# A change to a kernel

A Trainium2 kernel in Tile. Each change is traced through the code before it is run; then its result is given, and at the end why.

## The kernel

This version passes the check below. Parts that the changes do not touch are left out, as marked.

~~~python
from contextlib import ExitStack
import concourse.bass as bass
import concourse.tile as tile
from concourse import mybir
from concourse.masks import make_identity
from concourse._compat import with_exitstack
F32 = mybir.dt.float32
I32 = mybir.dt.int32
AF = mybir.ActivationFunctionType
ALU = mybir.AluOpType
AX = mybir.AxisListType
PSUM = bass.MemoryType.PSUM
DRAM = bass.MemoryType.DRAM
SLOPE = 0.2
LOG_EPS = 1e-8
EPS = 1e-5
BIG = 1e38
DROP = -1e30
@with_exitstack
def gnn_stack(ctx: ExitStack, tc: tile.TileContext, x, adj, w_qv_t, a, w_out_t, src, dst,
              w1, w2, w3, l2_w, l2_bias, l3_w1_t, l3_b1, l3_g1, l3_be1, l3_w2_t, l3_b2, l3_g2, l3_be2, out):
    nc = tc.nc
    B, N, D = x.shape
    H, DH = a.shape
    E = src.shape[0]
    P = 128
    assert N == P and D == 2 * P and E == 4 * P and H * DH == D and DH == 64
    NE = E // P
    DC = D // P
    QB = 4
    NQ = B // QB
    R = QB * H
# ... lines 33 to 35 left out
    K3 = F3 // P
    const = ctx.enter_context(tc.tile_pool(name="const", bufs=1))
    dram = ctx.enter_context(tc.tile_pool(name="dram", bufs=1, space=DRAM))
    psum = ctx.enter_context(tc.tile_pool(name="psum", bufs=8, space=PSUM))
    def ctile(shape, name, dtype=F32, pool=const):
        return pool.tile(shape, dtype, tag=name, name=name)
    def ps(name):
        return psum.tile([P, 512], F32, tag="ps", name=name)
    x3_dram = [ctile([P, QB * D], f"x3d{q}", pool=dram) for q in range(NQ)]
    z_dram = [ctile([P, K3 * QB * N], f"zd{q}", pool=dram) for q in range(NQ)]
# ... lines 46 to 55 left out
    w2t = ctile([P, K3, D], "l3w2")
    sc1, sh1 = ctile([P, K3], "sc1"), ctile([P, K3], "sh1")
    sc2, sh2 = ctile([P, DC], "sc2"), ctile([P, DC], "sh2")
    bn_t = ctile([P, 8, 4], "bn_t")
    zpool = ctx.enter_context(tc.tile_pool(name="zpool", bufs=1))
    kept = {}
    def batch_norm(stats, c, vecs, scale, shift, slot):
        b, gamma, beta = (vecs[:, i, c:c + 1] for i in range(3))
        t = bn_t[:, slot]
        nc.vector.bn_aggr(t[:, 0:2], stats[:, c].rearrange("p q s -> p (q s)"))
        nc.scalar.activation(t[:, 2:3], t[:, 1:2], AF.Sqrt, bias=eps)
        nc.vector.tensor_scalar(t[:, 3:4], t[:, 0:1], b, b, op0=ALU.add, op1=ALU.subtract)
        nc.vector.reciprocal(t[:, 2:3], t[:, 2:3])
        nc.vector.tensor_mul(scale[:, c:c + 1], gamma, t[:, 2:3])
        nc.vector.scalar_tensor_tensor(shift[:, c:c + 1], t[:, 3:4], scale[:, c:c + 1], beta,
                                       op0=ALU.mult, op1=ALU.subtract, reverse1=True)
    def norm_stats(pool, r):
        n = r.shape[1]
        st = pool.tile([P, n, 6], F32, tag="ln_st", name="ln_st", bufs=3)
        mv = pool.tile([P, n, 2], F32, tag="ln_mv", name="ln_mv", bufs=3)
        for i in range(n):
            nc.vector.bn_stats(st[:, i, :], r[:, i, :])
        for i in range(n):
            nc.vector.bn_aggr(mv[:, i, :], st[:, i, :])
        return mv
    def norm_root(pool, mv):
        sd = pool.tile([P, mv.shape[1]], F32, tag="ln_sd", name="ln_sd", bufs=3)
        nc.scalar.activation(sd, mv[:, :, 1], AF.Sqrt, bias=eps)
        return sd
    def norm_apply(pool, r, mv, sd):
        n = r.shape[1]
        rs = pool.tile([P, n], F32, tag="ln_rs", name="ln_rs", bufs=3)
        nc.vector.reciprocal(rs, sd)
        for i in range(n):
            nc.vector.tensor_scalar(r[:, i, :], r[:, i, :], mv[:, i, 0:1], rs[:, i:i + 1],
                                    op0=ALU.subtract, op1=ALU.mult)
    def layer_norm(pool, r):
        mv = norm_stats(pool, r)
        norm_apply(pool, r, mv, norm_root(pool, mv))
    with ExitStack() as phase:
        cst = phase.enter_context(tc.tile_pool(name="cst", bufs=1))
        class Quad:
            pass
        quads = [Quad() for _ in range(NQ)]
        def cload(shape, name, ap, eng=None, dtype=F32, pool=cst):
            t = ctile(shape, name, dtype, pool)
            (eng or nc.sync).dma_start(t, ap)
            return t
        ws = phase.enter_context(tc.tile_pool(name="ws", bufs=2))
        wk = phase.enter_context(tc.tile_pool(name="wk", bufs=2))
        def load_x(q, tag="xr", bufs=3, pool=wk):
            t = pool.tile([P, QB, D], F32, tag=tag, name=f"{tag}{q}", bufs=bufs)
            nc.sync.dma_start(t, x[q * QB:(q + 1) * QB].rearrange("b n d -> n b d"))
            return t
        quads[0].xr = load_x(0)
# ... lines 111 to 125 left out
        def temp(name):
            return wk.tile([P, 512], F32, tag="t", name=name, bufs=6)
        def values_in(k, xg, copy=None):
            copy = copy or nc.vector.tensor_copy
            s = quads[k]
            s.xts = []
            for j in range(0, QB, 2):
                pt = ps("pt").rearrange("p (b c n) -> p b c n", b=2, c=DC)
                for t in range(2):
                    for c in range(DC):
                        nc.tensor.transpose(pt[:, t, c, :], xg[:, j + t, c * P:(c + 1) * P], ident)
                xt = temp("xt").rearrange("p (b c n) -> p b c n", b=2, c=DC)
                copy(xt, pt)
                s.xts.append(xt)
        def values(k, i, copy=None, queue=None):
            copy = copy or nc.vector.tensor_copy
            s = quads[k]
            if i == 0:
                s.qt = wk.tile([P, QB, D], F32, tag="xb", name=f"qt{k}", bufs=1)
                s.xv = ws.tile([P, QB, D], F32, tag="xv", name=f"xv{k}", bufs=3)
            pq = ps("pq")
            for c in range(DC):
                nc.tensor.matmul(pq, s.xts[i // 2][:, i % 2, c, :], wqv[:, c, :], start=(c == 0), stop=(c == DC - 1))
            nc.scalar.copy(s.qt[:, i, :], pq[:, :D])
            copy(s.xv[:, i, :], pq[:, D:])
            if i == QB - 1:
                s.qd = q_dram[k % 4]
                (queue or nc.sync).dma_start(s.qd, s.qt.rearrange("p b d -> p (b d)"))
        def gather(k, z=None):
            s = quads[k]
            s.z = z or [ws.tile([P, QB * D], F32, tag="zs", name=f"zs{k}_{c}", bufs=NE) for c in range(NE)]
            jobs = [(t, c) for t in range(2) for c in range(NE)]
            if k == 0:
                jobs = [(0, 0), (0, 1), (1, 0), (0, 2), (1, 1), (0, 3), (1, 2), (1, 3)]
            for t, c in jobs:
                idx, op = ((src_idx, ALU.bypass), (dst_idx, ALU.add))[t]
                nc.gpsimd.indirect_dma_start(out=s.z[c], out_offset=None, in_=s.qd,
                                             in_offset=bass.IndirectOffsetOnAxis(ap=idx[:, c:c + 1], axis=0),
                                             compute_op=op)
        def score(k, c):
            s = quads[k]
            if c == 0:
                s.es = ws.tile([P, NE, R], F32, tag="es", name=f"es{k}", bufs=1)
            z = s.z[c]
            nc.vector.scalar_tensor_tensor(z, z, SLOPE, z, op0=ALU.mult, op1=ALU.max)
            z3 = z.rearrange("p (b d) -> p b d", d=D)
            nc.vector.tensor_mul(z3, z3, a_bc.unsqueeze(1).to_broadcast([P, QB, D]))
            nc.vector.reduce_sum(s.es[:, c, :], z.rearrange("p (r d) -> p r d", d=DH), axis=AX.X)
            if c == NE - 1:
                nc.vector.tensor_add(s.es, s.es, log_col.unsqueeze(2).to_broadcast([P, NE, R]))
        def softmax_parts(k):
            s = quads[k]
            pe = ps("pe")
            for c in range(NE):
                nc.tensor.transpose(pe[:R, c * P:(c + 1) * P], s.es[:, c, :], ident)
            f = wk.tile([R, E], F32, tag="f", name="f", bufs=1)
            nc.vector.tensor_tensor_scan(f, reset_f, pe[:R, :], initial=0.0, op0=ALU.add, op1=ALU.max)
            yield
            m = wk.tile([R, E], F32, tag="m", name="m", bufs=1)
            nc.vector.tensor_tensor_scan(m[:, ::-1], reset_b[:, ::-1], f[:, ::-1], initial=0.0,
                                         op0=ALU.add, op1=ALU.max)
            yield
            e = wk.tile([R, E], F32, tag="e", name="e", bufs=1)
            nc.vector.tensor_sub(e, pe[:R, :], m)
            nc.scalar.activation(e, e, AF.Exp)
            yield
            nc.vector.tensor_tensor_scan(f, keep_f, e, initial=0.0, op0=ALU.mult, op1=ALU.add)
            yield
            nc.vector.tensor_tensor_scan(m[:, ::-1], keep_b[:, ::-1], f[:, ::-1], initial=0.0,
                                         op0=ALU.mult, op1=ALU.max)
            s.ex, s.den = e, m
        def attention(k):
            s = quads[k]
            pa = ps("pat")[:, :2 * NE * R].rearrange("p (s c r) -> p s c r", s=2, c=NE)
            for i, t in ((0, s.ex), (1, s.den)):
                for c in range(NE):
                    nc.tensor.transpose(pa[:, i, c, :], t[:, c * P:(c + 1) * P], ident[:R, :R])
            rden = wk.tile([P, NE, R], F32, tag="rden", name="rden", bufs=1)
            nc.vector.reciprocal(rden, pa[:, 1])
            s.at = wk.tile([P, NE, R], F32, tag="at", name="at", bufs=1)
            nc.vector.tensor_mul(s.at, rden, pa[:, 0])
        def scatter(k):
            s = quads[k]
            ad = att_dram[k % 2]
            for c in range(NE):
                nc.gpsimd.indirect_dma_start(out=ad, out_offset=bass.IndirectOffsetOnAxis(ap=att_idx[:, c:c + 1], axis=0),
                                             in_=s.at[:, c, :], in_offset=None)
            s.ad = wk.tile([P, N * R], F32, tag="ad", name=f"ad{k}", bufs=1)
            nc.sync.dma_start(s.ad, ad[:N * N, :].rearrange("(t s) r -> t (s r)", s=N))
        def by_row(k, j, copy=None):
            s = quads[k]
            if j == 0:
                s.adc = wk.tile([P, R, N], F32, tag="adc", name=f"adc{k}", bufs=1)
            (copy or nc.scalar.copy)(s.adc[:, j * H:(j + 1) * H, :],
                                     s.ad.rearrange("p (s r) -> p r s", r=R)[:, j * H:(j + 1) * H, :])
        def stage_a(k):
            s = quads[k]
            yts = []
            for j in range(0, QB, 2):
                py = ps("py").rearrange("p (b c n) -> p b c n", b=2, c=DC)
                for t in range(2):
                    for dc in range(DC):
                        for h in range(2):
                            r0 = (j + t) * H + dc * 2 + h
                            d0 = dc * P + h * DH
                            nc.tensor.matmul(py[h * DH:(h + 1) * DH, t, dc, :], s.xv[:, j + t, d0:d0 + DH], s.adc[:, r0, :],
                                             start=True, stop=True, tile_position=(0, h * DH))
                yt = temp("yt").rearrange("p (b c n) -> p b c n", b=2, c=DC)
                (nc.vector.tensor_copy if j else nc.scalar.copy)(yt, py)
                yts.append(yt)
            for j in range(0, QB, 2):
                po = ps("po").rearrange("p (b d) -> p b d", d=D)
                for t in range(2):
                    for dc in range(DC):
                        nc.tensor.matmul(po[:, t, :], yts[j // 2][:, t, dc, :], wo[:, dc, :],
                                         start=(dc == 0), stop=(dc == DC - 1))
                xj = s.xr[:, j:j + 2, :]
                nc.vector.tensor_add(xj, xj, po)
                layer_norm(wk, xj)
        def mix1(k, j):
            s = quads[k]
            pm = ps("pm").rearrange("p (b c n) -> p b c n", b=2, c=DC)
            for t in range(2):
                for dc in range(DC):
                    nc.tensor.matmul(pm[:, t, dc, :], s.xr[:, j + t, dc * P:(dc + 1) * P], wt_t,
                                     start=True, stop=True)
            mx = temp("mx").rearrange("p (b c n) -> p b c n", b=2, c=DC)
            nc.scalar.copy(mx, pm)
            if j == 0:
                s.mx = {}
                s.h1 = {}
                s.m2 = m2_tile()
            s.mx[j] = mx
        def first(k, i):
            s = quads[k]
            ph = ps("ph")
            for dc in range(DC):
                nc.tensor.matmul(ph, s.mx[i // 2 * 2][:, i % 2, dc, :], w1_sb[:, dc, :],
                                 start=(dc == 0), stop=(dc == DC - 1))
            h1 = temp("h1")
            nc.scalar.activation(h1, ph, AF.Relu)
            s.h1[i] = h1
        B11, B21, B22, T1, T2, T3, T4 = range(7)
        def m2_tile():
            return wk.tile([P, 7, 2, 2, N], F32, tag="m2", name="m2", bufs=1)
        def mix2(k, i):
            s = quads[k]
            pm = ps("pm2").rearrange("p (r c n) -> p r c n", r=2, n=N)
            for c in range(K1):
                nc.tensor.matmul(pm[:, c // 2, c % 2, :], s.h1[i][:, c * P:(c + 1) * P], wt_t, start=True, stop=True)
            m2 = [s.m2[:, t, :, i % 2, :] for t in range(7)]
            if i < 2:
                nc.vector.tensor_copy(s.m2[:, B11:B21 + 1, :, i, :], pm)
                return
            nc.scalar.copy(m2[B22], pm[:, 1])
            nc.vector.tensor_sub(m2[T1], pm[:, 0], m2[B11])
            nc.vector.tensor_sub(m2[T3], m2[B22], pm[:, 0])
            nc.vector.tensor_sub(m2[T2], m2[B22], m2[T1])
            nc.vector.tensor_sub(m2[T4], m2[B21], m2[T2])
        def second_sums():
            a11, a12 = w2_sb[:, :2, :512], w2_sb[:, 2:, :512]
            a21, a22 = w2_sb[:, :2, 512:], w2_sb[:, 2:, 512:]
            s1, s2, s4 = (w2_s[:, i] for i in range(3))
            nc.gpsimd.tensor_add(s1, a21, a22)
            nc.gpsimd.tensor_sub(s2, s1, a11)
            nc.gpsimd.tensor_sub(a21, a11, a21)
            nc.gpsimd.tensor_sub(s4, a12, s2)
            second.blocks = {"A11": a11, "A12": a12, "A22": a22, "S1": s1, "S2": s2, "S3": a21, "S4": s4}
        def second(k, between):
            s = quads[k]
            s.h2 = [wk.tile([P, 2, QB, N], F32, tag="h2", name=f"h2_{g}", bufs=4) for g in range(4)]
            y, z, x = [None] * 2, [None] * 2, [None] * 2
            p1, u2, u3 = [None] * 2, [None] * 2, [None] * 2
            def product(bank, g, blk_a, blk_b):
                new = bank[g] is None
                if new:
                    bank[g] = ps("ph2").rearrange("p (i b n) -> p i b n", i=2, b=2)
                wa = second.blocks[blk_a]
                for i in range(2):
                    f = (2 * g + i) * P
                    for c in range(2):
                        nc.tensor.matmul(bank[g][:, i].rearrange("p b n -> p (b n)"), wa[:, c, f:f + P],
                                         s.m2[:, blk_b, c].rearrange("p b n -> p (b n)"),
                                         start=new and i == 0 and c == 0, stop=i == 1 and c == 1,
                                         skip_group_check=True)
            def keep(to, g, name):
                to[g] = temp(name).rearrange("p (i b n) -> p i b n", i=2, b=2)
                nc.scalar.copy(to[g], y[g])
            def block(g, row, col):
                return s.h2[2 * row + g][:, :, 2 * col:2 * col + 2, :]
            def total(g, row, col, bank, kept_):
                nc.vector.tensor_add(block(g, row, col), bank[g], kept_[g])
            def relu(g, row, col, src_=None):
                h = block(g, row, col)
                nc.scalar.activation(h, h if src_ is None else src_, AF.Relu)
            def after(i):
                for f in between.get(i, ()):
                    f()
            product(y, 0, "A11", B11)
            keep(p1, 0, "p1")
            after(0)
            product(z, 0, "S1", T1)
            after(1)
            product(y, 1, "A11", B11)
            keep(p1, 1, "p1")
            after(2)
            product(y, 0, "S2", T2)
            keep(u2, 0, "u2")
            after(3)
            product(x, 0, "A12", B21)
            total(0, 0, 0, x, p1)
            after(4)
            product(y, 1, "S2", T2)
            keep(u2, 1, "u2")
            relu(0, 0, 0)
            after(5)
            product(y, 0, "S3", T3)
            keep(u3, 0, "u3")
            total(0, 1, 1, z, u3)
            after(6)
            product(z, 1, "S1", T1)
            relu(0, 1, 1)
            after(7)
            product(y, 1, "S3", T3)
            keep(u3, 1, "u3")
            total(1, 1, 1, z, u3)
            after(8)
            product(y, 0, "A22", T4)
            relu(0, 1, 0, y[0])
            relu(1, 1, 1)
            after(9)
            product(z, 0, "S4", B22)
            total(0, 0, 1, z, u2)
            after(10)
            product(y, 1, "A22", T4)
            relu(1, 1, 0, y[1])
            relu(0, 0, 1)
            after(11)
            product(x, 1, "A12", B21)
            total(1, 0, 0, x, p1)
            after(12)
            product(z, 1, "S4", B22)
            total(1, 0, 1, z, u2)
            relu(1, 0, 0)
            relu(1, 0, 1)
            after(13)
        def third(k, j, between=None):
            s = quads[k]
            p3 = ps("p3")
            for t in range(2):
                if t and between:
                    between()
                for f in range(K2):
                    nc.tensor.matmul(p3[:, t * D:(t + 1) * D], s.h2[f // 2][:, f % 2, j + t, :], w3_sb[:, f, :],
                                     start=(f == 0), stop=(f == K2 - 1))
            s3 = temp("s3")
            nc.scalar.copy(s3, p3)
            if j == 0:
                s.s3 = {}
            s.s3[j] = s3
        def third_mix(k, j):
            s = quads[k]
            po = ps("po1")
            nc.tensor.matmul(po, wt_t, s.s3[j], start=True, stop=True)
            xj = s.xr[:, j:j + 2, :]
            nc.vector.tensor_add(xj, xj, po.rearrange("p (b d) -> p b d", d=D))
            s.mv = norm_stats(wk, xj)
        def third_norm(k, j):
            s = quads[k]
            xj = s.xr[:, j:j + 2, :]
            norm_apply(wk, xj, s.mv, norm_root(wk, s.mv))
            if j == 0:
                s.xb = wk.tile([P, QB, D], F32, tag="xb", name=f"xb{k}", bufs=1)
            nc.gpsimd.tensor_add(s.xb[:, j:j + 2, :], xj, bias.unsqueeze(1).to_broadcast([P, 2, D]))
        def stage_e(k):
            s = quads[k]
            mss, po, pt = {}, None, None
            def mix(i):
                nonlocal pt
                ms = wk.tile([P, 3 * DC * N], F32, tag="ms", name="ms").rearrange("p (k c n) -> p k c n", k=3, c=DC)
                pm = ps("pm3").rearrange("p (c k n) -> p c k n", c=DC, k=2)
                for dc in range(DC):
                    nc.tensor.matmul(pm[:, dc].rearrange("p k n -> p (k n)"), s.xr[:, i, dc * P:(dc + 1) * P],
                                     split_t.rearrange("p k n -> p (k n)"), start=True, stop=True)
                nc.scalar.copy(ms[:, 1:3].rearrange("p k c n -> p c k n"), pm)
                pt = ps("pt3")[:, :DC * N].rearrange("p (c n) -> p c n", c=DC)
                for dc in range(DC):
                    nc.tensor.transpose(pt[:, dc, :], s.xr[:, i, dc * P:(dc + 1) * P], ident)
                nc.vector.tensor_mul(ms[:, 0], pt, diag_bc.unsqueeze(1).to_broadcast([P, DC, N]))
                mss[i] = ms
            def prod(i):
                nonlocal po
                if i % 2 == 0:
                    po = ps("po2").rearrange("p (b d) -> p b d", d=D)
                for n3, (t, dc) in enumerate((t, dc) for t in range(3) for dc in range(DC)):
                    nc.tensor.matmul(po[:, i % 2, :], mss[i][:, t, dc, :], l2w[:, t, dc, :],
                                     start=(n3 == 0), stop=(n3 == 3 * DC - 1))
                if i % 2:
                    xj = s.xr[:, i - 1:i + 1, :]
                    nc.vector.tensor_add(xj, s.xb[:, i - 1:i + 1, :], po)
            mix(0)
            mix(1)
            prod(0)
            mix(2)
            prod(1)
            mix(3)
            layer_norm(wk, s.xr[:, 0:2, :])
            prod(2)
            prod(3)
            layer_norm(wk, s.xr[:, 2:4, :])
            nc.sync.dma_start(x3_dram[k], s.xr.rearrange("p b d -> p (b d)"))
        def stage_f(k):
            s = quads[k]
            ag = [wk.tile([P, 3 * DC * N], F32, tag="ms", name="ag")[:, :QB * N] for _ in range(DC)]
            pas = [ps("pa") for _ in range(DC)]
            for i0, dc in ((i0, dc) for i0 in range(0, QB, 2) for dc in range(DC)):
                for i in (i0, i0 + 1):
                    nc.tensor.matmul(pas[dc][:, i * N:(i + 1) * N], s.xr[:, i, dc * P:(dc + 1) * P], ahat_t,
                                     start=True, stop=True)
            for dc, pa in enumerate(pas):
                if dc == 0:
                    nc.scalar.copy(ag[dc], pa)
                else:
                    nc.vector.tensor_copy(ag[dc], pa)
            s.ag = ag
        def hidden(k, c):
            s = quads[k]
            if c == 0:
                s.zt = zpool.tile([P, K3, QB * N], F32, tag="z", name="z", bufs=1)
            ph = ps("ph3")
            for dc in range(DC):
                nc.tensor.matmul(ph, l3w1[:, dc, c * P:(c + 1) * P], s.ag[dc],
                                 start=(dc == 0), stop=(dc == DC - 1))
            if k < NQ - 1:
                nc.scalar.copy(s.zt[:, c, :], ph)
            nc.vector.bn_stats(st1[:, c, k, :], ph)
            if k == NQ - 1:
                kept["z"] = s.zt
                batch_norm(st1, c, bn1, sc1, sh1, c)
                nc.scalar.activation(s.zt[:, c, :], ph, AF.Relu, bias=sh1[:, c:c + 1], scale=sc1[:, c:c + 1])
            elif c == K3 - 1:
                nc.sync.dma_start(z_dram[k], s.zt.rearrange("p c n -> p (c n)"))
        cst2 = phase.enter_context(tc.tile_pool(name="cst2", bufs=1))
# ... lines 469 to 473 left out
        l2w = ctile([P, 3, DC, D], "l2w", pool=cst2)
        bias = ctile([P, D], "bias", pool=cst2)
        l3w1 = ctile([P, DC, F3], "l3w1", pool=cst2)
        halves_left = []
        def scratch(name, dtype=F32):
            if not halves_left:
                t = wk.tile([P, 2, E], F32, tag="h2", name=name, bufs=4)
                halves_left.extend((t[:, 1], t[:, 0]))
            t = halves_left.pop()
            return t if dtype == F32 else t.bitcast(dtype)
        def iteration(k):
            a, c, b, e, g = k - 1, k, k + 1, k + 2, k + 3
            has_a, has_c, has_b, has_e, has_g = a >= 0, c < NQ, b < NQ, e < NQ, g < NQ
            first_one = k == 0
            if has_b and b > 2:
                quads[b].xr = load_x(b)
            if has_a:
                stage_e(a)
            if has_c:
                between = {i: [] for i in range(14)}
                if first_one:
                    between[1] += [lambda: attention(b), lambda: scatter(b)]
                if has_e:
                    for c_, i in enumerate((0, 5, 9, 13)):
                        between[i].append(lambda c_=c_: score(e, c_))
                if has_b:
                    for j, i in enumerate((3, 6, 10, 13)):
                        between[i].append(lambda j=j: by_row(b, j))
                second(c, between)
            if has_g and not first_one:
                values_in(g, quads[g].xg)
                if g + 1 < NQ:
                    quads[g + 1].xg = load_x(g + 1, "xg", 1, ws)
            if has_a:
                stage_f(a)
            steps = softmax_parts(e) if has_e else iter(())
            for i in range(QB):
                if has_g and not first_one:
                    values(g, i)
                if i in (1, 3):
                    next(steps, None)
            for i in range(K3):
                if has_a:
                    hidden(a, i)
                next(steps, None)
            if has_g:
                gather(g)
            if has_b:
                stage_a(b)
            if has_e:
                attention(e)
                scatter(e)
            if has_c:
                third(c, 0)
                if has_b:
                    third(c, 2)
                    third_mix(c, 0)
                    mix1(b, 0)
                    third_norm(c, 0)
                else:
                    third(c, 2, lambda: third_mix(c, 0))
                    third_norm(c, 0)
                third_mix(c, 2)
            if has_b:
                mix1(b, 2)
                first(b, 0)
            if has_c:
                third_norm(c, 2)
            if has_b:
                for i in range(QB):
                    if i + 1 < QB:
                        first(b, i + 1)
                    mix2(b, i)
        def start():
            cols_i = wk.tile([P, 2, NE], I32, tag="cols_i", name="cols_i", bufs=1)
            rows_i = [scratch(f"row_i{t}", I32) for t in range(2)]
# ... lines 550 to 554 left out
            pos = scratch("pos")
            nc.gpsimd.iota(pos, pattern=[[1, E]], base=0, channel_multiplier=0,
                           allow_small_or_imprecise_dtypes=True)
            small = [wk.tile([P, NE], F32, tag=f"small{i}", name=f"small{i}", bufs=1) for i in range(8)]
            pos_col, key_col, rank, pair_col, count, again, picked, weight = small
            nc.gpsimd.iota(pos_col, pattern=[[P, NE]], base=0, channel_multiplier=1,
                           allow_small_or_imprecise_dtypes=True)
            zero = m2_tile().rearrange("p t c b n -> p (t c b n)")[:, :N * R]
            nc.gpsimd.memset(zero, 0.0)
            nc.vector.memset(keep_f, 0.0)
            nc.vector.memset(keep_b, 0.0)
            ends = wk.tile([P, 4, NE], F32, tag="ends", name="ends", bufs=1)
            nc.vector.tensor_copy(ends[:, :2, :], cols_i)
            nc.vector.scalar_tensor_tensor(key_col, ends[:, 0, :], float(E), pos_col, op0=ALU.mult, op1=ALU.add)
            adj_idx = wk.tile([P, NE], I32, tag="adj_idx", name="adj_idx", bufs=1)
# ... lines 570 to 579 left out
            src_wide = wk.tile([P, NE, R], F32, tag="src_wide", name="src_wide", bufs=1)
# ... lines 581 to 592 left out
            def sorted_columns(t):
                pc = ps("pcol")[:, :NE * 2].rearrange("p (c t) -> p c t", t=2)
                for c in range(NE):
                    for i in range(NE):
                        nc.tensor.matmul(pc[:, c, :], perm[:, i, c * P:(c + 1) * P], ends[:, t:t + 2, i],
                                         start=(i == 0), stop=(i == NE - 1))
                return pc
# ... lines 600 to 611 left out
            z2 = zpool.tile([P, 2, QB * D], F32, tag="z", name="z_1", bufs=1)
# ... lines 613 to 674 left out
            pr = ps("diag_ps")[:, :N]
            nc.tensor.matmul(pr, ones, diag, start=True, stop=True)
            nc.vector.tensor_copy(diag_bc, pr)
            nc.vector.tensor_add(an, a_sb, ident)
            sums = wk.tile([P, 6], F32, tag="sums", name="sums", bufs=1)
            nc.vector.tensor_mul(diag, an, ident)
            nc.vector.reduce_sum(sums[:, 0:1], an, axis=AX.X)
            nc.vector.reduce_sum(sums[:, 1:2], diag, axis=AX.X)
            pr = ps("col_ps")[:, :1]
            nc.tensor.matmul(pr, an, ones[:, 0:1], start=True, stop=True)
            nc.vector.tensor_add(sums[:, 2:3], sums[:, 0:1], pr)
            nc.vector.tensor_sub(sums[:, 3:4], sums[:, 2:3], sums[:, 1:2])
            nc.scalar.activation(sums[:, 4:5], sums[:, 3:4], AF.Sqrt)
            dinv = sums[:, 5:6]
            nc.vector.reciprocal(dinv, sums[:, 4:5])
            nc.vector.tensor_scalar(diag, an, dinv, None, op0=ALU.mult)
            pr = ps("half_ps")[:, :N]
            nc.tensor.transpose(pr, diag, ident)
            nc.vector.tensor_scalar(ahat_t, pr, dinv, None, op0=ALU.mult)
            gather(2)
            second_sums()
            for c in range(NE - 1):
                score(1, c)
            for j in range(QB):
                by_row(0, j, nc.vector.tensor_copy if j % 2 else None)
            stage_a(0)
            values_in(3, xg3, nc.scalar.copy)
            quads[4].xg = load_x(4, "xg", 1, ws)
            for i in range(QB):
                values(3, i)
            score(1, NE - 1)
            nc.sync.dma_start(l3w1, l3_w1_t.rearrange("(c p) f -> p c f", p=P))
            nc.sync.dma_start(w2t, l3_w2_t.rearrange("(c p) f -> p c f", p=P))
            mix1(0, 0)
            mix1(0, 2)
            steps = softmax_parts(1)
            first(0, 0)
            next(steps)
            for i in range(QB):
                if i + 1 < QB:
                    first(0, i + 1)
                mix2(0, i)
                next(steps, None)
        with tc.manual_schedule(engines=None):
            start()
            for k in range(NQ + 1):
                iteration(k)
    with ExitStack() as phase:
        bufs = phase.enter_context(tc.tile_pool(name="bufs", bufs=1))
        cst = phase.enter_context(tc.tile_pool(name="cst3", bufs=1))
        keep = phase.enter_context(tc.tile_pool(name="keep", bufs=1))
        wk = phase.enter_context(tc.tile_pool(name="wk3", bufs=2))
        st2 = ctile([P, DC, NQ, 6], "st2", pool=cst)
        NB = 14
        def buf(name):
            return bufs.tile([P, 2 * QB * N], F32, tag="buf", name=name, bufs=NB)
        def load_z(q):
            if q == NQ - 1:
                return [kept["z"][:, 2 * h:2 * h + 2, :] for h in range(2)]
            z = [buf(f"zl{q}_{h}").rearrange("p (c n) -> p c n", c=2) for h in range(2)]
            zq = z_dram[q].rearrange("p (c n) -> p c n", c=K3)
            for h in range(2):
                nc.sync.dma_start(z[h], zq[:, 2 * h:2 * h + 2, :])
            return z
        order = [NQ - 1] + list(range(NQ - 1))
        outs = {}
        diag2 = ctile([P, DC, P], "diag2", pool=cst)
        shift_bc = ctile([P, D], "shift_bc", pool=cst)
        wide = ctile([P, DC, P], "wide", pool=cst)
        def halves(q, o, ag):
            nc.scalar.activation(ag[:, o, :2 * N], ag[:, o, :2 * N], AF.Identity, bias=sh2[:, o:o + 1],
                                 scale=sc2[:, o:o + 1])
        def spread(o):
            nc.vector.tensor_scalar(wide[:, o, :], ident, sh2[:, o:o + 1], None, op0=ALU.mult)
            nc.vector.tensor_scalar(diag2[:, o, :], ident, sc2[:, o:o + 1], None, op0=ALU.mult)
        with tc.manual_schedule(engines=None):
            for q in order:
                z = load_z(q)
                if q < NQ - 1:
                    for c in range(K3):
                        zc = z[c // 2][:, c % 2, :]
                        nc.scalar.activation(zc, zc, AF.Relu, bias=sh1[:, c:c + 1], scale=sc1[:, c:c + 1])
                ag = keep.tile([P, DC, QB * N], F32, tag=f"agg{q}", name=f"agg{q}", bufs=1)
                po = [ps("po3") for _ in range(DC)]
                jobs = [(o, c) for o in range(DC) for c in range(K3)]
                if q == NQ - 1:
                    jobs = [(o, c) for c in range(K3) for o in range(DC)]
                for o, c in jobs:
                    nc.tensor.matmul(po[o], w2t[:, c, o * P:(o + 1) * P], z[c // 2][:, c % 2, :],
                                     start=(c == 0), stop=(c == K3 - 1))
                for o in range(DC):
                    nc.vector.bn_stats(st2[:, o, q, :], po[o])
                    if q == order[-1]:
                        batch_norm(st2, o, bn2, sc2, sh2, K3 + o)
                        halves(0, o, outs[0])
                        spread(o)
                    nc.vector.tensor_copy(ag[:, o, :], po[o])
                outs[q] = ag
            x3s, sums, mvs, coefs = {}, {}, {}, {}
            def load_x3(q):
                x3s[q] = buf(f"x3l{q}").rearrange("p (b d) -> p b d", b=QB)
                nc.sync.dma_start(x3s[q], x3_dram[q].rearrange("p (b d) -> p b d", b=QB))
            def scaled(q):
                ag = outs[q]
                pt = [ps("pt3").rearrange("p (b d) -> p b d", d=D) for _ in range(2)]
                for o in range(DC):
                    if q > 0:
                        halves(q, o, ag)
                    for j in range(2):
                        nc.tensor.transpose(pt[0][:, j, o * P:(o + 1) * P], ag[:, o, j * N:(j + 1) * N], ident)
                if q == 0:
                    pr = ps("shift_ps")[:, :D]
                    nc.tensor.matmul(pr, ones, wide.rearrange("p o n -> p (o n)"), start=True, stop=True)
                    nc.scalar.copy(shift_bc, pr)
                nc.gpsimd.tensor_add(x3s[q][:, 2:, :], x3s[q][:, 2:, :], shift_bc.unsqueeze(1).to_broadcast([P, 2, D]))
                for j in range(2):
                    for o in range(DC):
                        nc.tensor.matmul(pt[1][:, j, o * P:(o + 1) * P], ag[:, o, (j + 2) * N:(j + 3) * N], diag2[:, o, :],
                                         start=(j == 0 and o == 0), stop=False, skip_group_check=True)
                nc.tensor.matmul(pt[1], ident, x3s[q][:, 2:, :], start=False, stop=True, skip_group_check=True)
                sums[q] = pt
            def moments(q, half):
                if half == 0:
                    mvs[q] = wk.tile([P, QB, 2], F32, tag="mv3", name="mv3", bufs=3)
                    moments.st = wk.tile([P, QB, 6], F32, tag="st3", name="st3", bufs=2)
# ... lines 800 to 805 left out
            def coefficients(q):
                rs = wk.tile([P, QB], F32, tag="rs3", name="rs3", bufs=2)
                nm = wk.tile([P, QB], F32, tag="nm3", name="nm3", bufs=2)
                nc.vector.reciprocal(rs, coefs[q])
                nc.vector.scalar_tensor_tensor(nm, mvs[q][:, :, 0], -1.0, rs, op0=ALU.mult, op1=ALU.mult)
                coefs[q] = (rs, nm)
# ... lines 812 to 830 left out
            for q in range(NQ + 1):
# ... lines 832 to 840 left out
                if q < NQ:
                    moments(q, 1)
                    sd = wk.tile([P, QB], F32, tag="sd3", name="sd3", bufs=2)
                    nc.scalar.activation(sd, mvs[q][:, :, 1], AF.Sqrt, bias=eps)
                    coefs[q] = sd
def kernel(**inputs):
# ... lines 847 to 876 left out
    for name, a in given.items():
        a = _np.ascontiguousarray(a)
        arrays[f"in_{name}_dram"] = a
        args.append(nc.dram_tensor(f"in_{name}_dram", a.shape, _mybir.dt.from_np(a.dtype), kind="ExternalInput").ap())
    o = nc.dram_tensor("out_0_dram", given["x"].shape, _mybir.dt.float32, kind="ExternalOutput").ap()
# ... lines 882 to 886 left out
~~~

## The check

Each version is built for the chip and then run in the instruction-level simulator with its race detector on. The run must end, and the outputs must be finite and agree with the reference within bounds. A version can fail by a data race, a semaphore race, a deadlock, NaN or inf, wrong values, a read of memory that it has not written, or a refusal by the build. The simulator fills memory that was never written with NaN and refuses most reads of bytes that still belong to an earlier tile. Tile gives a tile its slot at its first write; tiles of one tag take their slots in the order in which the code first writes them, while other ready work may be reordered; a deadlock over slots is found when the kernel is built.

## Change 1, to the kernel above

~~~diff
--- before.py
+++ after.py
@@ -231,7 +231,7 @@
                             nc.tensor.matmul(py[h * DH:(h + 1) * DH, t, dc, :], s.xv[:, j + t, d0:d0 + DH], s.adc[:, r0, :],
                                              start=True, stop=True, tile_position=(0, h * DH))
                 yt = temp("yt").rearrange("p (b c n) -> p b c n", b=2, c=DC)
-                (nc.vector.tensor_copy if j else nc.scalar.copy)(yt, py)
+                nc.scalar.copy(yt, py)
                 yts.append(yt)
             for j in range(0, QB, 2):
                 po = ps("po").rearrange("p (b d) -> p b d", d=D)
@@ -280,16 +280,18 @@
             nc.scalar.copy(m2[B22], pm[:, 1])
             nc.vector.tensor_sub(m2[T1], pm[:, 0], m2[B11])
             nc.vector.tensor_sub(m2[T3], m2[B22], pm[:, 0])
+        def late_sums(k):
+            m2 = [quads[k].m2[:, t].rearrange("p c b n -> p c (b n)") for t in range(7)]
             nc.vector.tensor_sub(m2[T2], m2[B22], m2[T1])
             nc.vector.tensor_sub(m2[T4], m2[B21], m2[T2])
         def second_sums():
             a11, a12 = w2_sb[:, :2, :512], w2_sb[:, 2:, :512]
             a21, a22 = w2_sb[:, :2, 512:], w2_sb[:, 2:, 512:]
             s1, s2, s4 = (w2_s[:, i] for i in range(3))
-            nc.gpsimd.tensor_add(s1, a21, a22)
-            nc.gpsimd.tensor_sub(s2, s1, a11)
-            nc.gpsimd.tensor_sub(a21, a11, a21)
-            nc.gpsimd.tensor_sub(s4, a12, s2)
+            nc.vector.tensor_add(s1, a21, a22)
+            nc.vector.tensor_sub(s2, s1, a11)
+            nc.vector.tensor_sub(a21, a11, a21)
+            nc.vector.tensor_sub(s4, a12, s2)
             second.blocks = {"A11": a11, "A12": a12, "A22": a22, "S1": s1, "S2": s2, "S3": a21, "S4": s4}
         def second(k, between):
             s = quads[k]
@@ -324,49 +326,49 @@
             product(y, 0, "A11", B11)
             keep(p1, 0, "p1")
             after(0)
-            product(z, 0, "S1", T1)
-            after(1)
             product(y, 1, "A11", B11)
             keep(p1, 1, "p1")
+            after(1)
+            product(x, 0, "A12", B21)
+            total(0, 0, 0, x, p1)
             after(2)
+            product(z, 0, "S1", T1)
+            after(3)
             product(y, 0, "S2", T2)
             keep(u2, 0, "u2")
-            after(3)
-            product(x, 0, "A12", B21)
-            total(0, 0, 0, x, p1)
             after(4)
             product(y, 1, "S2", T2)
             keep(u2, 1, "u2")
             relu(0, 0, 0)
             after(5)
+            product(x, 1, "A12", B21)
+            total(1, 0, 0, x, p1)
+            after(6)
             product(y, 0, "S3", T3)
             keep(u3, 0, "u3")
             total(0, 1, 1, z, u3)
-            after(6)
+            relu(1, 0, 0)
+            after(7)
             product(z, 1, "S1", T1)
-            relu(0, 1, 1)
-            after(7)
+            after(8)
             product(y, 1, "S3", T3)
             keep(u3, 1, "u3")
             total(1, 1, 1, z, u3)
-            after(8)
+            relu(0, 1, 1)
+            after(9)
             product(y, 0, "A22", T4)
             relu(0, 1, 0, y[0])
-            relu(1, 1, 1)
-            after(9)
+            after(10)
             product(z, 0, "S4", B22)
             total(0, 0, 1, z, u2)
-            after(10)
+            relu(1, 1, 1)
+            after(11)
             product(y, 1, "A22", T4)
             relu(1, 1, 0, y[1])
             relu(0, 0, 1)
-            after(11)
-            product(x, 1, "A12", B21)
-            total(1, 0, 0, x, p1)
             after(12)
             product(z, 1, "S4", B22)
             total(1, 0, 1, z, u2)
-            relu(1, 0, 0)
             relu(1, 0, 1)
             after(13)
         def third(k, j, between=None):
@@ -397,7 +399,7 @@
             if j == 0:
                 s.xb = wk.tile([P, QB, D], F32, tag="xb", name=f"xb{k}", bufs=1)
             nc.gpsimd.tensor_add(s.xb[:, j:j + 2, :], xj, bias.unsqueeze(1).to_broadcast([P, 2, D]))
-        def stage_e(k):
+        def stage_e(k, late=None):
             s = quads[k]
             mss, po, pt = {}, None, None
             def mix(i):
@@ -425,6 +427,8 @@
                     nc.vector.tensor_add(xj, s.xb[:, i - 1:i + 1, :], po)
             mix(0)
             mix(1)
+            if late is not None:
+                late_sums(late)
             prod(0)
             mix(2)
             prod(1)
@@ -483,38 +487,37 @@
             return t if dtype == F32 else t.bitcast(dtype)
         def iteration(k):
             a, c, b, e, g = k - 1, k, k + 1, k + 2, k + 3
-            has_a, has_c, has_b, has_e, has_g = a >= 0, c < NQ, b < NQ, e < NQ, g < NQ
-            first_one = k == 0
+            has_c, has_b, has_e, has_g = c < NQ, b < NQ, e < NQ, g < NQ
             if has_b and b > 2:
                 quads[b].xr = load_x(b)
-            if has_a:
-                stage_e(a)
+            if a > 0:
+                stage_e(a, c if has_c else None)
+            elif has_c:
+                late_sums(c)
             if has_c:
                 between = {i: [] for i in range(14)}
-                if first_one:
-                    between[1] += [lambda: attention(b), lambda: scatter(b)]
                 if has_e:
-                    for c_, i in enumerate((0, 5, 9, 13)):
+                    for c_, i in enumerate((0, 2, 7)):
                         between[i].append(lambda c_=c_: score(e, c_))
                 if has_b:
-                    for j, i in enumerate((3, 6, 10, 13)):
+                    for j, i in enumerate((1, 3, 8, 10)):
                         between[i].append(lambda j=j: by_row(b, j))
+                if has_g:
+                    between[11].append(lambda: values_in(g, quads[g].xg))
                 second(c, between)
-            if has_g and not first_one:
-                values_in(g, quads[g].xg)
-                if g + 1 < NQ:
-                    quads[g + 1].xg = load_x(g + 1, "xg", 1, ws)
-            if has_a:
-                stage_f(a)
+                if has_e:
+                    score(e, NE - 1)
+            if has_g and g + 1 < NQ:
+                quads[g + 1].xg = load_x(g + 1, "xg", 1, ws)
+            stage_f(a)
             steps = softmax_parts(e) if has_e else iter(())
             for i in range(QB):
-                if has_g and not first_one:
+                if has_g:
                     values(g, i)
-                if i in (1, 3):
+                if i > 1:
                     next(steps, None)
             for i in range(K3):
-                if has_a:
-                    hidden(a, i)
+                hidden(a, i)
                 next(steps, None)
             if has_g:
                 gather(g)
@@ -540,10 +543,44 @@
             if has_c:
                 third_norm(c, 2)
             if has_b:
-                for i in range(QB):
-                    if i + 1 < QB:
-                        first(b, i + 1)
-                    mix2(b, i)
+                firsts(b)
+        def firsts(b):
+            for i in range(QB):
+                if i + 1 < QB:
+                    first(b, i + 1)
+                mix2(b, i)
+        def iteration_0():
+            late_sums(0)
+            between = {i: [] for i in range(14)}
+            between[1] = [lambda: attention(1), lambda: scatter(1)]
+            for c, i in enumerate((2, 5, 7)):
+                between[i].append(lambda c=c: score(2, c))
+            second(0, between)
+            score(2, NE - 1)
+            gather(3)
+            third(0, 0)
+            steps = softmax_parts(2)
+            next(steps)
+            for j in (0, 1):
+                by_row(1, j)
+            third(0, 2)
+            next(steps)
+            for j in (2, 3):
+                by_row(1, j)
+            third_mix(0, 0)
+            third_norm(0, 0)
+            third_mix(0, 2)
+            third_norm(0, 2)
+            stage_a(1)
+            for _ in steps:
+                pass
+            attention(2)
+            scatter(2)
+            stage_e(0)
+            mix1(1, 0)
+            mix1(1, 2)
+            first(1, 0)
+            firsts(1)
         def start():
             cols_i = wk.tile([P, 2, NE], I32, tag="cols_i", name="cols_i", bufs=1)
             rows_i = [scratch(f"row_i{t}", I32) for t in range(2)]
@@ -691,17 +728,16 @@
             pr = ps("half_ps")[:, :N]
             nc.tensor.transpose(pr, diag, ident)
             nc.vector.tensor_scalar(ahat_t, pr, dinv, None, op0=ALU.mult)
+            values_in(3, xg3, nc.scalar.copy)
             gather(2)
-            second_sums()
             for c in range(NE - 1):
                 score(1, c)
             for j in range(QB):
                 by_row(0, j, nc.vector.tensor_copy if j % 2 else None)
             stage_a(0)
-            values_in(3, xg3, nc.scalar.copy)
+            for i in range(QB):
+                values(3, i, nc.scalar.copy)
             quads[4].xg = load_x(4, "xg", 1, ws)
-            for i in range(QB):
-                values(3, i)
             score(1, NE - 1)
             nc.sync.dma_start(l3w1, l3_w1_t.rearrange("(c p) f -> p c f", p=P))
             nc.sync.dma_start(w2t, l3_w2_t.rearrange("(c p) f -> p c f", p=P))
@@ -710,6 +746,7 @@
             steps = softmax_parts(1)
             first(0, 0)
             next(steps)
+            second_sums()
             for i in range(QB):
                 if i + 1 < QB:
                     first(0, i + 1)
@@ -717,7 +754,8 @@
                 next(steps, None)
         with tc.manual_schedule(engines=None):
             start()
-            for k in range(NQ + 1):
+            iteration_0()
+            for k in range(1, NQ + 1):
                 iteration(k)
     with ExitStack() as phase:
         bufs = phase.enter_context(tc.tile_pool(name="bufs", bufs=1))
@@ -725,9 +763,9 @@
         keep = phase.enter_context(tc.tile_pool(name="keep", bufs=1))
         wk = phase.enter_context(tc.tile_pool(name="wk3", bufs=2))
         st2 = ctile([P, DC, NQ, 6], "st2", pool=cst)
-        NB = 14
-        def buf(name):
-            return bufs.tile([P, 2 * QB * N], F32, tag="buf", name=name, bufs=NB)
+        NZ, NT = 8, 4
+        def buf(name, tag="zbuf"):
+            return bufs.tile([P, 2 * QB * N], F32, tag=tag, name=name, bufs=NZ if tag == "zbuf" else NT)
         def load_z(q):
             if q == NQ - 1:
                 return [kept["z"][:, 2 * h:2 * h + 2, :] for h in range(2)]
@@ -736,7 +774,6 @@
             for h in range(2):
                 nc.sync.dma_start(z[h], zq[:, 2 * h:2 * h + 2, :])
             return z
-        order = [NQ - 1] + list(range(NQ - 1))
         outs = {}
         diag2 = ctile([P, DC, P], "diag2", pool=cst)
         shift_bc = ctile([P, D], "shift_bc", pool=cst)
@@ -748,31 +785,127 @@
             nc.vector.tensor_scalar(wide[:, o, :], ident, sh2[:, o:o + 1], None, op0=ALU.mult)
             nc.vector.tensor_scalar(diag2[:, o, :], ident, sc2[:, o:o + 1], None, op0=ALU.mult)
         with tc.manual_schedule(engines=None):
-            for q in order:
-                z = load_z(q)
-                if q < NQ - 1:
-                    for c in range(K3):
-                        zc = z[c // 2][:, c % 2, :]
-                        nc.scalar.activation(zc, zc, AF.Relu, bias=sh1[:, c:c + 1], scale=sc1[:, c:c + 1])
-                ag = keep.tile([P, DC, QB * N], F32, tag=f"agg{q}", name=f"agg{q}", bufs=1)
+            ws_ = ctile([P, 4, 2, P], "l3w2_s", pool=cst)
+            a11, a12, a21, a22 = (w2t[:, 2 * h:2 * h + 2, o * P:(o + 1) * P] for o in range(2) for h in range(2))
+            s1, s2, s3, s4 = (ws_[:, i] for i in range(4))
+            def relu(z, c):
+                zc = z[c // 2][:, c % 2, :]
+                nc.scalar.activation(zc, zc, AF.Relu, bias=sh1[:, c:c + 1], scale=sc1[:, c:c + 1])
+            def out_tile(q):
+                outs[q] = keep.tile([P, DC, QB * N], F32, tag=f"agg{q}", name=f"agg{q}", bufs=1)
+                return outs[q]
+            def plain(q, z, jobs, last=False):
+                ag = out_tile(q)
                 po = [ps("po3") for _ in range(DC)]
-                jobs = [(o, c) for o in range(DC) for c in range(K3)]
-                if q == NQ - 1:
-                    jobs = [(o, c) for c in range(K3) for o in range(DC)]
                 for o, c in jobs:
                     nc.tensor.matmul(po[o], w2t[:, c, o * P:(o + 1) * P], z[c // 2][:, c % 2, :],
                                      start=(c == 0), stop=(c == K3 - 1))
                 for o in range(DC):
                     nc.vector.bn_stats(st2[:, o, q, :], po[o])
-                    if q == order[-1]:
+                    if last:
                         batch_norm(st2, o, bn2, sc2, sh2, K3 + o)
                         halves(0, o, outs[0])
                         spread(o)
                     nc.vector.tensor_copy(ag[:, o, :], po[o])
-                outs[q] = ag
+            class Pair:
+                pass
+            def begin(q):
+                d = Pair()
+                d.q = q
+                lower, upper = buf(f"zl{q}_0"), buf(f"zl{q + 1}_0")
+                d.z = [[lower, None], [upper, None]]
+                d.z[0][1], d.z[1][1] = buf(f"zl{q}_1"), buf(f"zl{q + 1}_1")
+                for h in range(2):
+                    for t in range(2):
+                        nc.sync.dma_start(d.z[t][h], z_dram[q + t][:, h * 2 * QB * N:(h + 1) * 2 * QB * N])
+                d.z = [[t.rearrange("p (c n) -> p c n", c=2) for t in row] for row in d.z]
+                (d.b11, d.b21), (d.b12, d.b22) = d.z
+                return d
+            def sums_of(d, i):
+                if i == 0:
+                    d.t = [buf(f"t{j}", "tbuf").rearrange("p (c n) -> p c n", c=2) for j in range(4)]
+                    nc.vector.tensor_sub(d.t[0], d.b12, d.b11)
+                elif i == 1:
+                    nc.vector.tensor_sub(d.t[1], d.b22, d.t[0])
+                elif i == 2:
+                    nc.gpsimd.tensor_sub(d.t[2], d.b22, d.b12)
+                else:
+                    nc.vector.tensor_sub(d.t[3], d.b21, d.t[1])
+            def product(bank, wa, zb, new):
+                for c in range(2):
+                    nc.tensor.matmul(bank, wa[:, c, :], zb[:, c, :], start=new and c == 0, stop=c == 1,
+                                     skip_group_check=True)
+            def kept_copy(d, name):
+                t = bufs.tile([P, QB * N], F32, tag="part", name=name, bufs=3)
+                nc.scalar.copy(t, d.y)
+                return t
+            def result(d, o, t, bank=None, part=None):
+                ag = outs[d.q + t][:, o, :]
+                if bank is None:
+                    nc.scalar.copy(ag, d.y)
+                else:
+                    nc.vector.tensor_add(ag, bank, part)
+                nc.vector.bn_stats(st2[:, o, d.q + t, :], ag)
+            def relus(d, i):
+                if d:
+                    for c in (0, 1):
+                        relu(d.z[i % 2], 2 * (i // 2) + c)
+            def pair(d, old, new):
+                if d:
+                    d.y, d.x, d.zb = ps("y3"), ps("x3p"), ps("z3")
+                    for t in range(2):
+                        out_tile(d.q + t)
+                    product(d.y, a11, d.b11, True)
+                    d.p1 = kept_copy(d, "p1_3")
+                    sums_of(d, 1)
+                    sums_of(d, 2)
+                if old:
+                    product(old.y, a22, old.t[3], False)
+                    result(old, 1, 0)
+                if d:
+                    sums_of(d, 3)
+                    product(d.zb, s1, d.t[0], True)
+                    relus(new, 0)
+                if old:
+                    product(old.zb, s4, old.b22, False)
+                    result(old, 0, 1, old.zb, old.u2)
+                if d:
+                    product(d.y, s2, d.t[1], False)
+                    d.u2 = kept_copy(d, "u2_3")
+                    relus(new, 1)
+                    if new:
+                        sums_of(new, 0)
+                    product(d.x, a12, d.b21, True)
+                    result(d, 0, 0, d.x, d.p1)
+                    relus(new, 2)
+                    product(d.y, s3, d.t[2], False)
+                    d.u3 = kept_copy(d, "u3_3")
+                    result(d, 1, 1, d.zb, d.u3)
+                    relus(new, 3)
+            nc.vector.tensor_add(s1, a21, a22)
+            nc.vector.tensor_sub(s2, s1, a11)
+            nc.vector.tensor_sub(s3, a11, a21)
+            nc.vector.tensor_sub(s4, a12, s2)
+            pairs = [begin(0)]
+            for i in range(4):
+                relus(pairs[0], i)
+            sums_of(pairs[0], 0)
+            plain(NQ - 1, load_z(NQ - 1), [(o, c) for c in range(K3) for o in range(DC)])
+            for q in range(0, NQ - 2, 2):
+                if q + 2 < NQ - 2:
+                    pairs.append(begin(q + 2))
+                else:
+                    z_last = load_z(NQ - 2)
+                d, n = q // 2, len(pairs)
+                pair(pairs[d], pairs[d - 1] if d else None, pairs[d + 1] if d + 1 < n else None)
+            for c in range(K3):
+                relu(z_last, c)
+            pair(None, pairs[-1], None)
+            plain(NQ - 2, z_last, [(o, c) for o in range(DC) for c in range(K3)], True)
             x3s, sums, mvs, coefs = {}, {}, {}, {}
+            NB = NZ + NT
             def load_x3(q):
-                x3s[q] = buf(f"x3l{q}").rearrange("p (b d) -> p b d", b=QB)
+                x3s[q] = buf(f"x3l{q}", "zbuf" if q % NB < NZ else "tbuf").rearrange("p (b d) -> p b d", b=QB)
                 nc.sync.dma_start(x3s[q], x3_dram[q].rearrange("p (b d) -> p b d", b=QB))
             def scaled(q):
                 ag = outs[q]
~~~

### Trace

1. Hunks in order.
 - `stage_a`: both `yt` copies go to the scalar engine.
 - `mix2`: T2 and T4 move to `late_sums(k)`, over both column halves.
 - `second_sums`: GpSimd to vector.
 - `second`: products, keeps, totals and relus reordered (banks y, x, z; tags "t", "h2").
 - `stage_e`: optional `late_sums`.
 - `iteration`: starts at k=1; `values_in` at slot 11; scores at 0, 2, 7 and after.
 - New `firsts` and `iteration_0`.
 - `start`: `values_in(3)` earlier, `values(3)` with scalar copies, `second_sums` later.
 - Second phase: tag "buf" with 14 slots becomes "zbuf" 8 and "tbuf" 4; new tag "part" with 3, new tile `ws_`; blocks 0..NQ-3 go through a seven-product scheme in pairs, NQ-1 and NQ-2 through `plain`.

2. `late_sums`: does the view cover what the products read? `s.m2` is [P,7,2,2,N], and `[:, t]` merged gives [P,2,256]. `mix2` writes B11 and B21 for i=0,1, and B22, T1, T3 for i=2,3 at column i%2. T2=B22-T1 and T4=B21-T2 then cover both columns. `late_sums(0)` opens `iteration_0`. At k=1, `a > 0` is false and the `elif` calls `late_sums(1)`. At k=2 and later, `stage_e(a, c)` calls it before `second(c)`. At k=NQ it gets None. T2 and T4 always precede their products.

3. `second`, g=0: y = A11B11 (p1), +S2T2 (u2), +S3T3 (u3), +A22T4. x+p1 is C11. z = S1T1, and z+u3 is read before S4B22 is added; then z+u2 is C12. For g=1: y p1, x1 total, y S2 earlier, z1 S1T1, y S3, z+u3, y A22, z S4. Each keep precedes the next product on its bank. Relus: (0,00), (1,00), (0,11), (0,10), (1,11), (1,10), (0,01), (1,01); all eight, each after its total or, for (0,10) and (1,10), after its A22 product. First writes of "h2" run 0, 1, 2, 3; for k ≥ 1 the four older tiles end with the preceding `third`.

4. Can `values_in` at slot 11 starve tag "t" (6 slots)? Order is p1_0, p1_1, u2_0, u2_1, u3_0, u3_1, xt, xt. Both p1 tiles were read by the two C11 totals before then, so two slots are free. The xt tiles end in `values`, before `third` asks for s3. PSUM at slot 11: y0, x0, x1, z0 are done, y1 is finished by a relu and z1 is live; two "pt" banks fit in 8.

5. `iteration_0`. Softmax 1 has four yields; `start` still gives 1+4 calls, so `s.ex` and `s.den` exist at slot 1. Scores of 2 run at 2, 5, 7 and after; es(1) was consumed by softmax 1's transposes. `gather(3)` follows `score(2, 3)`, so the four "zs" slots free first, and q_dram[3] was written by `values(3)`. `by_row(1, j)` reads `ad` from `scatter(1)`; adc(0) ended in `stage_a(0)`. `scatter(2)` comes after by_row(1) and replaces `ad`. Softmax 2 runs after all scores and is drained before `attention(2)`.

6. Tag "xb" has one slot, shared by `qt` and `xb`. Start's qt(3) leaves by DMA, xb(0) is written by `third_norm(0, ·)` and read by `stage_e(0)` in the same function, then qt(4) comes at k=1. At k=1, values(4) precedes third_norm(1); stage_e(1) at k=2 reads xb before qt(5). No overlap with a pending reader written later.

7. Is anything skipped for quad 0? `stage_e(0)` is in `iteration_0`; at k=1 `stage_f(0)` and `hidden(0, ·)` run. xr(3) is loaded at k=2, after stage_f(0), with 3 slots. `stage_e(0)` needs `split_t`, `diag_bc` and `l2w`; the split and l2w writers lie in left-out lines, and no writer is printed in an iteration. At k=NQ, a=NQ-1 still fills `kept["z"]`. Softmax steps: i=2,3 and four more make six, enough.

8. `start`. `xg3` was already used below the new line, and only printed statements lie between the two places, so its definition stands above both. Its two xt tiles now span `stage_a(0)`, which adds two yt: four of six. `values(3)` stays after `stage_a(0)`, which frees xv(0). `second_sums` precedes `iteration_0`, and its operands are SBUF weights; the vector engine may take them. w2_s's allocation is left out.

9. Second phase algebra. With a[o][h] from w2t, K3=4: a11 and a12 are output 0 with input halves 0 and 1. `(d.b11, d.b21), (d.b12, d.b22) = d.z` has the block index as column. t0=b12-b11, t1=b22-t0, t2=b22-b12, t3=b21-t1; s1..s4 match S1..S4. Results (0,0), (1,1), (0,1), (1,0) are x+p1, z+u3, z+u2, y. The z+u3 read is written before the next `pair` adds S4. Each operand is [P,128] by [P,512], one bank. The DMA columns `h*1024:(h+1)*1024` match chunks 2h and 2h+1.

10. Are sums taken after the relus? `relus` 0, 1 cover the first halves of both blocks, then `sums_of(new, 0)`; 2 and 3 cover b21 and b22 before the next pair's sums. Pair 0 receives all four first. Yes.

11. "zbuf" with 8 slots: pair 0 takes four, pair 1 four, pair 2 is begun before pair(1, old=0). Does its fourth load hang? Pair 0's b11, b12, b21 have no later readers; b22 is still read by `product(old.zb, s4, old.b22, False)`. That DMA waits on TensorE. TensorE before that product needs pair 1's sums and s1, all from loads issued earlier. The only scalar work on pair 2 before it is `relus(new, 0)`, which uses the first load. The second relu needs the second load, which also precedes the blocked one in the sync queue. No cycle. `z_last` needs two slots, taken from dead b11 and b12.

12. "tbuf": new t0 takes dead slot d.t0 after S1T1 and t1; t1 and t2 follow the S2 and S3 products; t3 is written after `product(old.y, a22, old.t[3])`. "part": at a new p1 only old u2 lives; it is read before the new u2 copy. PSUM: three new banks plus two old ones, five of eight. Closed.

13. Statistics: `result` writes st2 for 0..NQ-3, `plain` for NQ-1 and NQ-2. `pair(None, ...)` finishes (1,0) and (0,1) of the last pair before the final `batch_norm`; `halves(0, o, outs[0])` finds block 0 complete. For odd NQ the pairing would overlap NQ-2; B is not printed, and even NQ fits. Operands: one PSUM input per vector add; GpSimd's t2 is SBUF only.

14. `load_x3`: NB=12, q%12 below 8 goes to zbuf, the rest to tbuf, eight and four. The calling lines are left out; NB is defined before them. Space: 14×4 KiB becomes 12×4+3×2+4 = 58 KiB, 2 KiB growth; the total cannot be formed.

15. The numerics add one more level of fp32 differences, as the first phase already does. No fault emerges. The riskiest access is the load over pair d-1's b22 slot, closed by the S4 product not depending on any new load. Remaining doubt lies in unseen prefetch lines, space and parity of NQ. The forecast is a pass.

Verdict before the run: it passes the check (chance of passing: 80 in 100).

### Result

The version passed the check. It also gave the right result on a Trainium2 chip.

## Why change 1 passed

A near version deadlocked:

~~~text
DeadlockException: Deadlock detected!
Tile xv3_592 (needed by I-597, InstTensorCopy from kernel.py::150) is waiting for a slot of tag 'xv' of pool 'ws' (bufs=3); all of that tag's slots are held by xv0_265, xv1_357, xv2_488.
If the tiles on a line above must be live at the same time, raise bufs= for their tag or give some of them another tag.
  line 1015, in kernel: with _tile.TileContext(nc) as tc:
~~~

From that version to this one:

~~~diff
--- before.py
+++ after.py
@@ -730,7 +730,4 @@
             nc.vector.tensor_scalar(ahat_t, pr, dinv, None, op0=ALU.mult)
             values_in(3, xg3, nc.scalar.copy)
-            for i in range(QB):
-                values(3, i, nc.scalar.copy)
-            quads[4].xg = load_x(4, "xg", 1, ws)
             gather(2)
             for c in range(NE - 1):
@@ -739,4 +736,7 @@
                 by_row(0, j, nc.vector.tensor_copy if j % 2 else None)
             stage_a(0)
+            for i in range(QB):
+                values(3, i, nc.scalar.copy)
+            quads[4].xg = load_x(4, "xg", 1, ws)
             score(1, NE - 1)
             nc.sync.dma_start(l3w1, l3_w1_t.rearrange("(c p) f -> p c f", p=P))
~~~

The tightest place is tag `xv` in pool `ws`, with `bufs=3`. `values` allocates `s.xv` at i == 0 and writes it with `copy(s.xv[:, i, :], pq[:, D:])`. The readers of quad 0's tile are the `py` matmuls in `stage_a(0)`. This version keeps `stage_a(0)` ahead of `for i in range(QB): values(3, i, nc.scalar.copy)`, so `xv0` can end before `xv3` is first written. Only `values_in(3, xg3, nc.scalar.copy)` moved up, and it takes tag "t" slots, not `xv`.

The near version ran `values(3, ...)` before `gather(2)` and `stage_a(0)`. Its message says `xv3_592`, needed by I-597, waits while `xv0_265`, `xv1_357` and `xv2_488` hold all three slots. The message names the waiting tile and the holders but not the rest of the cycle. Likely the blocked copy stood ahead of the scalar copies of `by_row(0, ...)`, which write the `adc` that the `py` matmuls of `stage_a(0)` read, and the end of those matmuls would free `xv0`.

The rule, a fourth tile of a three-slot tag needs an earlier tile's last reader not to stand behind the fourth tile's first write, directly or through what that reader waits for, comes from `bufs=3` and the message. Later trips keep it: `values(g, i)` at k follows `stage_a(k)`, issued one iteration earlier. For k=1 that is `stage_a(1)` in `iteration_0`.

The trace in hindsight. The forecast was right. Step 8 decided it: "`values(3)` stays after `stage_a(0)`, which frees xv(0)". The near version's message confirms that line. It gave no count of the three slots and did not follow `xv` into later iterations; the order there holds too.

One detail of step 4 is wrong: at slot 11 bank y1 is not yet finished, because `product(y, 1, "A22", T4)` and `relu(1, 1, 0, y[1])` stand below `after(11)`. Banks y1 and z1 are both live there, and with two "pt" banks that makes four of eight, so the step's conclusion stands. 

Steps 7, 8, 13 and 14 met left-out or unprinted facts: the writers of `split_t` and `l2w`, the allocation of `w2_s`, the parity of NQ, the calls of `load_x3` and the space total. The pass settles these doubts for this build, and the run on the chip gave the right result. Step 15 ranked the load over `b22` as riskiest; no run shown changes that order.

To carry over. When a change moves a stage that allocates a rotating tile under `manual_schedule`, count that tag's live tiles at the new place and, if they hold all its slots, check that the last reader of at least one of them does not stand behind the new tile's first write, either in one engine's order or through what that reader waits for.
